# A change to a kernel

A Trainium2 kernel in Tile. Each change is traced through the code before it is run; then its result is given, and at the end why.

## The inputs

From the reference program:

~~~python
kernel_name = 'mk_prb_d1_jaxref_r2_1632b0'
~~~

The reference program's inputs, by name, type and shape:

~~~text
L0_attn_x: float32 [8, 1024, 512]
L0_attn_wq: float32 [512, 16, 32]
L0_attn_wk: float32 [512, 16, 32]
L0_attn_wv: float32 [512, 16, 32]
L0_attn_wo: float32 [512, 512]
L0_attn_omega: float32 [128, 32]
L0_attn_ln1_g: float32 [512]
L0_attn_ln1_b: float32 [512]
L0_attn_w1: float32 [512, 2048]
L0_attn_b1: float32 [2048]
L0_attn_w2: float32 [2048, 512]
L0_attn_b2: float32 [512]
L0_attn_ln2_g: float32 [512]
L0_attn_ln2_b: float32 [512]
L0_ffn_W_r: float32 [512, 512]
L0_ffn_W_k: float32 [512, 512]
L0_ffn_W_v: float32 [512, 512]
L0_ffn_mu_r: float32 [512]
L0_ffn_mu_k: float32 [512]
~~~

## The kernel

This version passes the check below.

~~~python
import heapq
import math
from contextlib import ExitStack
from itertools import islice
import concourse.bass as bass
import concourse.tile as tile
from concourse import mybir
from concourse._compat import with_exitstack
F32 = mybir.dt.float32
F16 = mybir.dt.float16
I32 = mybir.dt.int32
AF = mybir.ActivationFunctionType
ALU = mybir.AluOpType
AX = mybir.AxisListType
PSUM = bass.MemoryType.PSUM
DRAM = bass.MemoryType.DRAM
NB, S, D = 8, 1024, 512
H, HK, M = 16, 32, 128
FF = 2048
NG = 4
BLK = 512
XO = 16
NBK = NB * S // BLK
SX = 4.0
SW = 256.0
SV = 4.0
SU = 16.0
SG = 16.0
SKA = 4.0
KSC = 32.0 ** -0.25
EPSP = 0.375
LNA = math.log(EPSP / (1e-6 * 128.0 ** 0.5))
ZSUM = 2.0 ** 8
BF16 = mybir.dt.bfloat16
QLO = ['p', 'v', 'p', 'v']
BF16 = mybir.dt.bfloat16
NU = NB * 8
KPOOL = {"v", "skk", "e2", "ekh", "ekl", "kvp0", "kvp1", "kvp2", "kvp3", "kvb0", "kvb1", "kvb2", "kvb3",
         "xt", "nbL", "mvL", "mxk", "bik", "nsqk", "kvr", "kvz", "eps"}
CPOOL = {"xb", "mx4", "xs", "df", "xm", "kr", "rsg"}
QPOOL = {"xq", "skq", "eq", "pq", "nm", "rc", "ot", "oT", "mxq", "biq", "nsqq", "zq", "epq", "w1s"}
U2_BUFS = 6
WPOOL = {"v": 4, "q": 1}
LASTF = 10
CM0 = 6
TK = 72.55
TQ = 72.6
TC = 78.8
TM = 81.6
QT = (0.68, 0.77, 0.86, 0.95)
QDT = (0.27, 0.49)
QDF = (0.45, 0.75)
QF = (0.10, 0.30, 0.52, 0.90)
@with_exitstack
def block_kernel(ctx, tc, x, wq, wk, wv, wo, om3, ln1_g, ln1_b, w1, b1, w2, b2,
                 ln2_g, ln2_b, wr, wkk, wvv, mu_r, mu_k, out):
    nc = tc.nc
    dram = ctx.enter_context(tc.tile_pool(name="dram", bufs=1, space=DRAM))
    xn_d = [dram.tile([128, D], F32, name=f"xnd{i}") for i in range(NB * 8)]
    xt_d = [dram.tile([128, 2, 4, BLK], F16, name=f"xtd{i}") for i in range(NBK)]
    w1_d = [dram.tile([128, 2, 4, 128], F16, name=f"w1d{i}") for i in range(16)]
    w2_d = [dram.tile([128, 2, 512], F16, name=f"w2d{i}") for i in range(16)]
    z_d = [dram.tile([128, NG, 2, 4, 33], F16, name=f"zd{i}") for i in range(NB)]
    ep_d = [dram.tile([128, NG, 4, 33], F32, name=f"epd{i}") for i in range(NB)]
    ff_d = [dram.tile([128, D], F32, name=f"ffd{i}") for i in range(NB * 8)]
    pmm = ctx.enter_context(tc.tile_pool(name="pmm", bufs=2, space=PSUM))
    mem = {"n": 0}
    def mmt(shape, name):
        mem["n"] += 1
        if "px" in mem and mem["n"] % 3 == 0:
            return mem["px"].tile(shape, F32, name=name, tag="mm")
        return pmm.tile(shape, F32, name=name, tag="mm")
    wp = ctx.enter_context(tc.tile_pool(name="wA", bufs=1))
    sp = ctx.enter_context(tc.tile_pool(name="spA", bufs=2))
    low = ExitStack()
    early = ExitStack()
    proj = ExitStack()
    last = ExitStack()
    qctx = ExitStack()
    mctx = ExitStack()
    pools = {}
    P = {}
    pin = {"pe": None}
    def open_k():
        pools["wk"] = early.enter_context(tc.tile_pool(name="wK", bufs=1, side="right"))
        pools["k"] = early.enter_context(tc.tile_pool(name="spK", bufs=2, side="right"))
    def open_c():
        pools["wc"] = low.enter_context(tc.tile_pool(name="wC", bufs=1))
        pools["c"] = low.enter_context(tc.tile_pool(name="spC", bufs=2))
    def open_q():
        early.close()
        pools["wq"] = qctx.enter_context(tc.tile_pool(name="wQ", bufs=1, side="right"))
        pools["q"] = qctx.enter_context(tc.tile_pool(name="spQ", bufs=2, side="right"))
    def open_m():
        low.close()
        pools["wm"] = mctx.enter_context(tc.tile_pool(name="wM", bufs=1))
        pools["m"] = mctx.enter_context(tc.tile_pool(name="spM", bufs=2))
    def open_p():
        mem["px"] = proj.enter_context(tc.tile_pool(name="pmx", bufs=1, space=PSUM))
        pac = proj.enter_context(tc.tile_pool(name="pac", bufs=1, space=PSUM))
        ppj = proj.enter_context(tc.tile_pool(name="ppj", bufs=2, space=PSUM, side="right"))
        P["pj"] = (ppj, "pj", [128, 2, 4, 128])
        P["ac"] = (pac, "ac", [128, 512])
        mem["ac"] = pst("kac", "ac")
    def after(ins, name):
        tc.add_manual_dep(
            ins, name, mybir.DependencyInfo(mybir.DependencyClass.NoSync, mybir.DependencyReason.DATA),
            reason="issue order",
        )
    def chained(key, r):
        if key in pin:
            if pin[key]:
                after(r.ins, pin[key])
            pin[key] = r.ins.name
        return r
    def mm(*a, **k):
        return chained("pe", nc.tensor.matmul(*a, **k))
    def mm3(ps, stat, mov, sel_s, sel_m):
        n = 0
        for c in range(4):
            for a, w in ((0, 0), (0, 1), (1, 0)):
                mm(ps, sel_s(stat[a], c), sel_m(mov[w], c), start=(n == 0), stop=(n == 11))
                n += 1
    def tail_banks():
        for key in ("act", "dve", "gps", "spq"):
            pin[key] = None
        proj.close()
        del mem["px"]
        pS = last.enter_context(tc.tile_pool(name="pS", bufs=2, space=PSUM, reuse_waits="tile"))
        P["pj"] = (pS, "pS", [128, 1, 4, 128])
        P["ac"] = (pS, "pS", [128, 512])
        mem["acc"] = mctx.enter_context(
            tc.tile_pool(name="pacc", bufs=4, space=PSUM, side="right", reuse_waits="tile")
        )
    def end_banks():
        last.close()
        mem["pw"] = mctx.enter_context(tc.tile_pool(name="pw", bufs=2, space=PSUM, reuse_waits="tile"))
    def st(shape, dt, name, bufs=2, tag=None):
        tag = tag or name
        pool = pools["k"] if tag in KPOOL else pools["c"] if tag in CPOOL else pools["q"] if tag in QPOOL else sp
        return pool.tile(shape, dt, name=name, tag=tag, bufs=bufs)
    def sm_(shape, dt, name, bufs=2, tag=None):
        return pools["m"].tile(shape, dt, name=name, tag=tag or name, bufs=bufs)
    def pst(name, k):
        pool, tag, shape = P[k]
        return pool.tile(shape, F32, name=name, tag=tag)
    def pac_t(name, n, pat=None, at=None, **kw):
        t = pst(name, "ac")[:, 0:n] if at is None else mem["ac"][:, at:at + n]
        return t.rearrange(pat, **kw) if pat else t
    class Pinned:
        def __init__(self, eng, key):
            self.eng, self.key = eng, key
            pin[key] = None
        def __getattr__(self, nm):
            f = getattr(self.eng, nm)
            return lambda *a, **k: chained(self.key, f(*a, **k))
    dve, act, gps, spq = (
        Pinned(nc.vector, "dve"), Pinned(nc.scalar, "act"), Pinned(nc.gpsimd, "gps"), Pinned(nc.sync, "spq")
    )
    def us(t):
        return t / 15.4
    MM3 = 2.56
    def slot_pe(j):
        q = j + 8
        o = 2 if j % 4 in (1, 2) and 0 < j < 59 else 0
        f = j < 4 * NBK
        return [(0.0, MM3 * f), (2.56, MM3 * f), (5.12, MM3 * (j > 0)), (7.68, 0.6 * (q - 1 < NU)),
                (8.28, MM3 * (q + 1 < NU)), (10.84, MM3 * f), (13.4, 0.6 * (q - 1 < NU)), (14.0, MM3 * o),
                (16.56, MM3 * f), (19.12, 0.22 * (q < NU)), (19.34, MM3 * (j > 0)), (21.9, 0.22 * (q < NU)),
                (22.12, MM3 * f), (24.68, 0.22 * (q < NU)), (24.9, MM3 * f), (27.46, 0.22 * (q < NU))]
    warps = {}
    def warp(j, t):
        while t >= 27.68:
            j, t = j + 1, t - 27.68
        if j not in warps:
            r, tab = 0.0, []
            for a, d in slot_pe(j):
                d = max(d, 0.02)
                tab.append((a, r, d))
                r += d
            warps[j] = tab, r
        tab, ln = warps[j]
        a, r, d = [e for e in tab if e[0] <= t + 1e-6][-1]
        nx = min([e[0] for e in tab if e[0] > t + 1e-6], default=27.68)
        return TM + j + (r + (t - a) / (nx - a) * d) / ln
    def Y(j, t):
        return 0 if j is None else (warp(j, t),)
    def stats(pool, t, mv, tag, bufs=2):
        bst = pool.tile([128, 6], F32, name="bst" + tag, tag="bst" + tag, bufs=bufs)
        dve.bn_stats(bst, t)
        dve.bn_aggr(mv, bst)
    def rsqrt(pool, mv, eps, tag, scale=1.0, bufs=2):
        n = mv.shape[1]
        def sm(nm):
            return pool.tile([128, n], F32, name=nm + tag, tag=nm + tag, bufs=bufs)
        v = sm("va")
        dve.tensor_scalar(v, mv[:, :, 1], eps, None, ALU.add)
        y = sm("rs")
        yi = y.bitcast(I32)
        dve.tensor_scalar(yi, v.bitcast(I32), 1, None, ALU.logical_shift_right)
        dve.tensor_scalar(yi, yi, -1, 0x5F3759DF, ALU.mult, ALU.add)
        w = sm("nw")
        dve.tensor_tensor(w, v, y, ALU.mult)
        dve.tensor_tensor(w, w, y, ALU.mult)
        dve.scalar_tensor_tensor(w, w, -10.0 / 3.0, w, ALU.add, ALU.mult)
        dve.scalar_tensor_tensor(y, w, 5.0, y, ALU.add, ALU.mult)
        kap = -3.0 * scale / 16.0
        dve.scalar_tensor_tensor(w, v, kap * 9.0 / 64.0, y, ALU.mult, ALU.mult)
        dve.tensor_tensor(w, w, y, ALU.mult)
        dve.scalar_tensor_tensor(y, w, -3.0 * kap, y, ALU.add, ALU.mult)
        return y
    def ln_stats(pool, ts, eps, tag, scale=1.0, bufs=2):
        n = len(ts)
        mv = pool.tile([128, n, 2], F32, name="mv" + tag, tag="mv" + tag, bufs=bufs)
        for i, t in enumerate(ts):
            stats(pool, t, mv[:, i, :], tag, bufs)
        y = rsqrt(pool, mv, eps, tag, scale, bufs)
        return [(mv[:, i, 0:1], y[:, i:i + 1]) for i in range(n)]
    ones16 = wp.tile([128, 128], F16)
    gps.memset(ones16, 1.0)
    zmean = wp.tile([128, 128], BF16)
    gps.memset(zmean, 1.0 / ZSUM)
    epsc = wp.tile([128, 1], F32)
    gps.memset(epsc, EPSP)
    lnac = wp.tile([128, 1], F32)
    gps.memset(lnac, LNA)
    oms = wp.tile([96, 128], F16)
    mur = wp.tile([128, 4], F32)
    muk = wp.tile([128, 4], F32)
    def consts():
        o3 = sp.tile([96, 128], F32, tag="e", bufs=4, name="o3")
        spq.dma_start(out=o3, in_=om3)
        omf = sp.tile([96, 128], F16, tag="e", bufs=4, name="omf")
        act.activation(omf, o3, AF.Copy, scale=SU)
        oml = sp.tile([96, 128], F16, tag="e", bufs=4, name="oml")
        dve.scalar_tensor_tensor(oml, o3, SU, omf, ALU.mult, ALU.subtract)
        dve.tensor_copy(oms[0:64, :], omf[0:64, :])
        dve.tensor_copy(oms[64:96, :], oml[64:96, :])
        spq.dma_start(out=mur, in_=mu_r)
        spq.dma_start(out=muk, in_=mu_k)
    W = {}
    WSRC = {"v": wv, "k": wk, "q": wq, "fk": wkk, "fr": wr, "fv": wvv, "o": wo}
    def load_w(nm):
        pool = pools["wk"] if nm in "vk" else wp if nm == "q" else pools["wq"] if nm == "o" else pools["wc"]
        wh = pool.tile([128, 4, 512], F16, name="wh" + nm)
        wl = pool.tile([128, 4, 512], F16, name="wl" + nm)
        W[nm] = (wh, wl)
        n = 4 if nm == "v" else 2
        for c0 in range(0, 4, n):
            sts = []
            for c in range(c0, c0 + n):
                t = sp.tile([128, 512], F32, name="wst", tag="e", bufs=4)
                spq.dma_start(out=t, in_=WSRC[nm][c * 128:(c + 1) * 128, :])
                sts.append(t)
            yield 0.35
            for c, t in zip(range(c0, c0 + n), sts):
                act.activation(wh[:, c, :], t, AF.Copy, scale=SW)
                if nm in WPOOL and c < WPOOL[nm]:
                    act.activation(t, t, AF.Copy, scale=SW)
                    gps.tensor_tensor(wl[:, c, :], t, wh[:, c, :], ALU.subtract)
                else:
                    dve.scalar_tensor_tensor(wl[:, c, :], t, SW, wh[:, c, :], ALU.mult, ALU.subtract)
                yield 0.1
    xblk = {}
    xbt = {}
    xst = {}
    xts = {}
    xmv = {}
    vt = {}
    stk = {}
    kst = {}
    nrm = {}
    qst = {}
    kvp = {}
    kvz = {}
    ots = {}
    zq = {}
    xq = {}
    def Lx(i):
        xt = xts[i] = st([128, D], F32, "xt", 6)
        spq.dma_start(out=xt, in_=x[i * 128:(i + 1) * 128, :])
    def Ls(i):
        n, k = divmod(i, 4)
        if k == 0:
            xmv[n] = st([128, 4, 2], F32, "mvL", 2)
        stats(pools["k"], xts[i], xmv[n][:, k, :], "L")
    def Lr(n):
        mv = xmv[n]
        y = rsqrt(pools["k"], mv, 1e-5, "L", SX)
        nb = st([128, 4], F32, "nbL", 2)
        dve.scalar_tensor_tensor(nb, mv[:, :, 0], -1.0, y, ALU.mult, ALU.mult)
        xst[n] = (nb, y)
    def Ln(b, j):
        blk = j // 4
        i = b * 8 + j
        if j % 4 == 0:
            xb = st([128, 2, 4, XO + BLK], F16, "xb", 3)
            if blk == 0:
                gps.memset(xb[:, :, :, XO - 1:XO], 0.0)
            else:
                gps.tensor_copy(
                    xb[:, :, :, XO - 1:XO], xbt[b, blk - 1][:, :, :, XO + BLK - 1:XO + BLK]
                )
            xbt[b, blk] = xb
            xblk[b, blk] = (xb[:, 0], xb[:, 1])
        xb = xbt[b, blk]
        tt = slice((j % 4) * 128 + XO, (j % 4) * 128 + XO + 128)
        xt = xts.pop(i)
        nb, rs = xst[i // 4]
        act.activation(xt, xt, AF.Identity, bias=nb[:, i % 4:i % 4 + 1], scale=rs[:, i % 4:i % 4 + 1])
        yield us(0.65)
        hl = st([128, 2, D], F16, "u2", U2_BUFS)
        act.copy(hl[:, 0, :], xt)
        yield us(0.75)
        gps.tensor_tensor(hl[:, 1, :], xt, hl[:, 0, :], ALU.subtract)
        yield us(2.6)
        spq.dma_start(
            out=xb[:, :, :, tt], in_=hl.rearrange("p z (c k) -> p (z c) k", c=4), transpose=True
        )
        spq.dma_start(out=xn_d[i], in_=xt)
    def xstore(b, blk):
        spq.dma_start(out=xt_d[b * 2 + blk], in_=xbt[b, blk][:, :, :, XO:XO + BLK])
    def V(b, j):
        xp = xblk[b, j // 4]
        tt = slice((j % 4) * 128 + XO, (j % 4) * 128 + XO + 128)
        ps = mmt([128, 512], "psv")
        mm3(ps, xp, W["v"], lambda t, c: t[:, c, tt], lambda t, c: t[:, c, :])
        p3 = ps.rearrange("p (h k) -> p h k", h=H)
        sc = SV / (SX * SW)
        yield us(2.7)
        v = st([128, H, 65], F16, "v", 7)
        vt[b, j] = v
        gps.memset(v[:, :, 32:33], 1.0)
        act.activation(v[:, :, 0:32], p3, AF.Copy, scale=sc)
        yield us(2.3)
        dve.scalar_tensor_tensor(v[:, :, 33:65], p3, sc, v[:, :, 0:32], ALU.mult, ALU.subtract)
    def Lq(b, u):
        blk = u // NG
        xq[b, blk] = st([128, 2, 4, BLK], F16, "xq", 1)
        spq.dma_start(out=xq[b, blk], in_=xt_d[b * 2 + blk])
    def Lz(b):
        z = st([128, NG, 2, 4, 33], F16, "zq", 2)
        spq.dma_start(out=z, in_=z_d[b])
        ep = st([128, NG, 4, 33], F32, "epq", 2)
        spq.dma_start(out=ep, in_=ep_d[b])
        zq[b] = (z, ep)
    def proj_a(kind, b, u, j=None):
        blk, g = divmod(u, NG)
        ps = mmt([128, 512], "psu")
        gs = slice(g * 128, (g + 1) * 128)
        if kind == "k":
            mov, tsl = xblk[b, blk], slice(XO, XO + BLK)
        else:
            t = xq[b, blk]
            mov, tsl = (t[:, 0], t[:, 1]), slice(0, BLK)
        mm3(ps, W[kind], mov, lambda t, c: t[:, c, gs], lambda t, c: t[:, c, tsl])
        sc = KSC * SU / (SX * SW)
        yield us(2.65) if kind == "k" else Y(j, 10.9)
        u2 = st([128, 2, BLK], F16, "u2", U2_BUFS)
        act.activation(u2[:, 0, :], ps, AF.Copy, scale=sc)
        yield us(1.2) if kind == "k" else Y(j, 11.6)
        dve.scalar_tensor_tensor(u2[:, 1, :], ps, sc, u2[:, 0, :], ALU.mult, ALU.subtract)
        yield us(1.2) if kind == "k" else Y(j, 12.5)
        ud = dram.tile([128, 2, BLK], F16, name="ud", tag="ud" + kind, bufs=8)
        spq.dma_start(out=ud, in_=u2)
        stk[kind, b, u] = ud
        uT = st([128, 2, 4, 128], F16, "u2", U2_BUFS)
        spq.dma_start(out=uT, in_=u2.rearrange("p z (t k) -> p (z t) k", t=4), transpose=True)
        nrm[kind, b, u] = uT
    def norm(kind, b, u, j=None):
        uT = nrm[kind, b, u]
        uu = st([128, 4, 4, 32], F32, "e", 4)
        gps.tensor_tensor(uu.rearrange("p t h k -> p t (h k)"), uT[:, 0], uT[:, 1], ALU.add)
        uu = uu.rearrange("p t h k -> p (t h) k")
        yield us(4.0) if kind == "k" else Y(j, 27.68 + 7.2)
        act.activation(uu, uu, AF.Square, scale=1.0 / SU)
        yield us(5.0) if kind == "k" else Y(j, 27.68 + 9.6)
        sq = st([128, 16], F32, "sq")
        dve.tensor_reduce(sq, uu, AX.X, ALU.add)
        nsq = st([128, 16], F32, "nsq" + kind, 3)
        if kind == "k":
            yield us(1.2)
            act.activation(nsq, sq, AF.Identity, scale=-0.5, bias=lnac)
        else:
            dve.tensor_scalar(nsq, sq, -0.5, LNA, ALU.mult, ALU.add)
        nrm[kind, b, u] = nsq
    def proj_l(kind, b, u):
        ud = stk[kind, b, u]
        sk = st([96, 4, BLK], F16, "sk" + kind, 2)
        for r, z in ((0, 0), (32, 1), (64, 0)):
            spq.dma_start(
                out=sk[r:r + 32, :, :], in_=ud[:, z, :].rearrange("(j k) t -> k j t", j=4)
            )
        stk[kind, b, u] = sk
    def KB(b, u, p):
        sk, nsq = stk["k", b, u], nrm["k", b, u]
        e = st([128, 2, 4, 128], F32, "e2", 2)
        pj = pst("pj", "pj")
        for w in range(2):
            for h in range(4):
                mm(
                    pj[:, w, h, :], sk[:, h, (p * 2 + w) * 128:(p * 2 + w + 1) * 128], oms, start=True, stop=True
                )
        yield us(1.0)
        mx = st([128, 8], F32, "mxk", 4)
        dve.tensor_reduce(mx, pj.rearrange("p w h m -> p (w h) m"), AX.X, ALU.max)
        yield us(1.3)
        bi = st([128, 8], F32, "bik", 4)
        dve.scalar_tensor_tensor(bi, mx, -1.0 / (SU * SU), nsq[:, p * 8:p * 8 + 8], ALU.mult, ALU.add)
        yield us(1.5 if p == 0 else 4.4)
        for w in range(2):
            for h in range(4):
                act.activation(
                    e[:, w, h, :], pj[:, w, h, :], AF.Exp, bias=bi[:, w * 4 + h:w * 4 + h + 1],
                    scale=1.0 / (SU * SU),
                )
            yield us(1.45)
        eh = st([128, 2, 4, 128], F16, "ekh", 3)
        el = st([128, 2, 4, 128], F16, "ekl", 3)
        act.activation(eh, e, AF.Identity, bias=epsc)
        yield us(5.5)
        dve.scalar_tensor_tensor(el, e, EPSP, eh, ALU.add, ALU.subtract)
        kst[b, u, p] = (eh, el)
    def KC(b, u):
        blk, g = divmod(u, NG)
        ac = pac_t("ackv", 260, "p (h k) -> p h k", at=0, h=4)
        for t in range(4):
            eh, el = kst[b, u, t // 2]
            v = vt[b, blk * 4 + t]
            for h in range(4):
                hh = g * 4 + h
                mm(
                    ac[:, h, :], eh[:, t % 2, h, :], v[:, hh, :], start=(t == 0 and h == 0), stop=False,
                    skip_group_check=True,
                )
                mm(
                    ac[:, h, 0:33], el[:, t % 2, h, :], v[:, hh, 0:33], start=False,
                    stop=(t == 3 and h == 3), skip_group_check=True,
                )
        yield us(2.5)
        if blk == 0:
            kp = st([128, 4, 65], F32, f"kvp{g}", 1)
            dve.tensor_copy(kp, ac)
            kvp[b, g] = kp
        else:
            kt = kvp[b, g]
            dve.tensor_tensor(kt, kt, ac, ALU.add)
        if blk:
            zb = st([128, 4], BF16, f"kvb{g}", 1)
            dve.tensor_copy(zb, kt[:, :, 32:33].rearrange("p h o -> p (h o)"))
            yield us(0.9)
            gps.tensor_tensor(kt[:, :, 0:32], kt[:, :, 0:32], kt[:, :, 33:65], ALU.add)
            kvz[b, g] = (kt, zb)
    def KD(b, g):
        kt, zb = kvz[b, g]
        sm = pac_t("acs", 4, at=500)
        mm(sm, zmean, zb, start=True, stop=True)
        yield us(8.6)
        rz = st([128, 4], F32, "kvr", 2)
        dve.reciprocal(rz, sm)
        eng = gps if b < NB - 1 else dve
        if b < NB - 1:
            yield us(0.6)
        kn = kt[:, :, 0:33]
        eng.tensor_tensor(kn, kn, rz[:, :, None].to_broadcast([128, 4, 33]), ALU.mult)
        z = st([128, 2, 4, 33], F16, "kvz", 2)
        eng.tensor_copy(z[:, 0], kn)
        eng.tensor_tensor(z[:, 1], kn, z[:, 0], ALU.subtract)
        kvz[b, g] = z
    def KE(b, g):
        z = kvz[b, g]
        sm = pac_t("acs", 132, "p (h k) -> p h k", at=320, h=4)
        mm(sm, ones16, z[:, 0], start=True, stop=False)
        mm(sm, ones16, z[:, 1], start=False, stop=True)
        yield us(1.3)
        ep = st([128, 4, 33], F32, "eps", 2)
        act.activation(ep, sm, AF.Copy, scale=EPSP)
        yield us(2.5)
        spq.dma_start(out=z_d[b][:, g], in_=z)
        spq.dma_start(out=ep_d[b][:, g], in_=ep)
    mixd = {}
    kact = {}
    rr = {}
    def mix(bk, p, m0, m1):
        def to(share):
            return (m0 + share * (m1 - m0),)
        b, blk = divmod(bk, 2)
        hh, ll = xblk[b, blk]
        mixd.setdefault(bk, {})
        xm = {nm: st([128, 2, BLK], F32, "xm", 2) for nm in "kr"}
        o = XO - 1
        for w in range(2):
            c = p * 2 + w
            xs = st([128, BLK + 1], F32, "xs", 1)
            gps.tensor_tensor(xs, hh[:, c, o:o + BLK + 1], ll[:, c, o:o + BLK + 1], ALU.add)
            yield to(0.07 + 0.36 * w)
            df = st([128, BLK], F32, "df", 1)
            gps.tensor_tensor(df, xs[:, 1:BLK + 1], xs[:, 0:BLK], ALU.subtract)
            for nm, mu, f in (("k", muk, 0.21), ("r", mur, 0.28)):
                yield to(f + 0.36 * w)
                dve.scalar_tensor_tensor(
                    xm[nm][:, w], df, mu[:, c:c + 1], xs[:, 0:BLK], ALU.mult, ALU.add
                )
            yield to(0.36 + 0.36 * w)
        cs = slice(p * 2, p * 2 + 2)
        for nm, f in (("k", 0.81), ("r", 0.97)):
            if p == 0:
                mixd[bk][nm] = st([128, 2, 4, BLK], F16, "mx4", 4)
            m = mixd[bk][nm]
            act.copy(m[:, 0, cs, :], xm[nm])
            yield to(f)
            dve.tensor_tensor(m[:, 1, cs, :], xm[nm], m[:, 0, cs, :], ALU.subtract)
            yield to(f + 0.03)
    def ffn_k(bk, d):
        if d == 0:
            kact[bk] = st([128, 2, 4, BLK], F16, "kx4", 4, "mx4")
        k4 = kact[bk]
        m = mixd[bk]["k"]
        ps = mmt([128, BLK], "psk")
        ds = slice(d * 128, (d + 1) * 128)
        mm3(ps, W["fk"], (m[:, 0], m[:, 1]), lambda t, c: t[:, c, ds], lambda t, c: t[:, c, :])
        yield us(3.2)
        kr = st([128, BLK], F32, "kr", 2)
        act.activation(kr, ps, AF.Relu, scale=SKA ** 0.5 / (SX * SW))
        yield us(0.8)
        act.activation(kr, kr, AF.Square)
        yield us(0.8)
        act.copy(k4[:, 0, d, :], kr)
        yield us(0.8)
        gps.tensor_tensor(k4[:, 1, d, :], kr, k4[:, 0, d, :], ALU.subtract)
    def ffn_r(bk, t):
        m = mixd[bk]["r"]
        ps = mmt([128, 512], "psr")
        tt = slice(t * 128, (t + 1) * 128)
        mm3(ps, (m[:, 0], m[:, 1]), W["fr"], lambda a, c: a[:, c, tt], lambda a, c: a[:, c, :])
        yield us(3.2)
        r = st([128, 512], F32, "rsg", 2)
        act.activation(r, ps, AF.Tanh, scale=0.5 / (SX * SW))
        rr[bk, t] = r
    def ffn_o(bk, t):
        k4 = kact[bk]
        ps = mmt([128, 512], "psf")
        tt = slice(t * 128, (t + 1) * 128)
        mm3(ps, (k4[:, 0], k4[:, 1]), W["fv"], lambda a, c: a[:, c, tt], lambda a, c: a[:, c, :])
        yield us(3.2)
        r = rr[bk, t]
        dve.scalar_tensor_tensor(r, r, 1.0, ps, ALU.add, ALU.mult)
        yield us(4.2)
        spq.dma_start(out=ff_d[bk * 4 + t], in_=r)
    def QB(b, u, t, j=None):
        if t == 0:
            qst[b, u] = []
        p = (19.12, 21.9, 24.68, 27.46)[t]
        sk, nsq = stk["q", b, u], nrm["q", b, u]
        e = st([128, 4, 128], F32, "e", 4)
        pj = pst("pj", "pj")[:, 0]
        for h in range(4):
            mm(pj[:, h, :], sk[:, h, t * 128:(t + 1) * 128], oms, start=True, stop=True)
        yield Y(j, p + 0.3)
        mx = st([128, 4], F32, "mxq", 4)
        dve.tensor_reduce(mx, pj, AX.X, ALU.max)
        yield Y(j, p + 1.05)
        bi = st([128, 4], F32, "biq", 4)
        dve.scalar_tensor_tensor(bi, mx, -1.0 / (SU * SU), nsq[:, t * 4:t * 4 + 4], ALU.mult, ALU.add)
        yield Y(j, p + 1.3)
        for h in range(4):
            act.activation(e[:, h, :], pj[:, h, :], AF.Exp, bias=bi[:, h:h + 1], scale=1.0 / (SU * SU))
        eq = st([128, 2, 4, 128], F16, "eq", 3)
        act.copy(eq[:, 0], e)
        yield Y(j, p + (3.9 if t == 0 else 3.1))
        eng = dve if QLO[t] == "v" else gps
        eng.tensor_tensor(eq[:, 1], e, eq[:, 0], ALU.subtract)
        yield Y(j, p + (5.3 if t == 0 else 4.2))
        pq = st([128, 2, 4, 128], F16, "pq", 4)
        spq.dma_start(out=pq, in_=eq.rearrange("p z h m -> p (z h) m"), transpose=True)
        qst[b, u].append(pq)
    def QD(b, u, p, j=None):
        blk, g = divmod(u, NG)
        zt, et = zq[b]
        z, ep = zt[:, g], et[:, g]
        if p == 0:
            ots[b, u] = st([128, 4, 128], F32, "ot", 2)
        ot = ots[b, u]
        ac = pac_t("acn", 264, "p (w h k) -> p w h k", w=2, h=4)
        for w in range(2):
            pq = qst[b, u][p * 2 + w]
            for h in range(4):
                for a, c in ((0, 0), (0, 1), (1, 0)):
                    mm(
                        ac[:, w, h, :], pq[:, a, h, :], z[:, c, h, :], start=(a + c == 0), stop=(a == 1),
                        skip_group_check=True,
                    )
        yield Y(j, (8.4, 14.05)[p])
        nm = st([128, 2, 4, 33], F32, "nm", 2)
        dve.tensor_tensor(
            nm.rearrange("p w h k -> p w (h k)"),
            ac.rearrange("p w h k -> p w (h k)"),
            ep.rearrange("p h k -> p (h k)")[:, None, :].to_broadcast([128, 2, 132]),
            ALU.add,
        )
        rc = st([128, 8], F32, "rc", 3)
        dve.reciprocal(rc, nm[:, :, :, 32:33].rearrange("p w h o -> p (w h o)"))
        dve.tensor_tensor(
            ot[:, p * 2:p * 2 + 2, :].rearrange("p w (h k) -> p (w h) k", h=4),
            nm[:, :, :, 0:32].rearrange("p w h k -> p (w h) k"),
            rc[:, :, None].to_broadcast([128, 8, 32]),
            ALU.mult,
        )
    def QE(b, u, j=None):
        ot = ots[b, u]
        o2 = st([128, 2, 4, 128], F16, "u2", U2_BUFS)
        act.copy(o2[:, 0], ot)
        yield Y(j, 16.5)
        gps.tensor_tensor(o2[:, 1], ot, o2[:, 0], ALU.subtract)
        yield Y(j, 18.0)
        oT = st([128, 2, 4, 128], F16, "oT", 6)
        spq.dma_start(out=oT, in_=o2.rearrange("p z t k -> p (z t) k"), transpose=True)
        ots[b, u] = (oT[:, 0], oT[:, 1])
    x1T = {}
    x1s = {}
    gel = {}
    accs = {}
    w1t = {}
    cst = {}
    w2t = {}
    def bvec(src, name):
        t = pools["wm"].tile([128, D], F32, name=name, tag=name, bufs=1)
        spq.dma_start(out=t, in_=src[None, :].to_broadcast([128, D]))
        cst[name] = t
    def mlp_consts():
        bvec(ln1_g, "g1")
        bvec(ln1_b, "be1")
        b1t = cst["b1"] = pools["wm"].tile([128, 16], F32, name="b1t")
        spq.dma_start(out=b1t, in_=b1)
        bvec(b2, "bb2")
        w2t[0] = pools["wm"].tile([128, 16, 512], F16, name="w2h")
        w2t[1] = pools["wm"].tile([128, 16, 512], F16, name="w2l")
    def split_mlp(k):
        fc = k // 2
        stg = st([128, 512], F32, "e", 4)
        if k % 2 == 0:
            src = w1[:, fc * 128:(fc + 1) * 128].rearrange("(c p) k -> p c k", p=128)
            dst = w1_d[fc].rearrange("p z c k -> p z (c k)")
            spq.dma_start(out=stg.rearrange("p (c k) -> p c k", c=4), in_=src)
        else:
            dst = w2_d[fc]
            spq.dma_start(out=stg, in_=w2[fc * 128:(fc + 1) * 128, :])
        yield us(4.5)
        hl = st([128, 2, 512], F16, "u2", U2_BUFS)
        act.activation(hl[:, 0], stg, AF.Copy, scale=SW)
        yield us(0.8)
        act.activation(stg, stg, AF.Copy, scale=SW)
        yield us(0.8)
        gps.tensor_tensor(hl[:, 1], stg, hl[:, 0], ALU.subtract)
        yield us(4.0)
        spq.dma_start(out=dst, in_=hl)
    def get_w1(n, fc):
        t = w1t[n, fc] = st([128, 2, 4, 128], F16, "w1s", 4)
        spq.dma_start(out=t, in_=w1_d[fc])
    def load_w2(fc):
        for z in range(2):
            spq.dma_start(out=w2t[z][:, fc, :], in_=w2_d[fc][:, z])
    XSC = SV * SW
    xns = {}
    def Ln2(i):
        xns[i] = sm_([128, D], F32, "xn", 2)
        spq.dma_start(out=xns[i], in_=xn_d[i])
    def O(n, t, tev=None):
        b, blk = divmod(n, 2)
        i = n * 4 + t
        xn = xns.pop(i)
        ps = mmt([128, 512], "pso")
        o4 = [[ots[b, blk * 4 + c][z] for c in range(4)] for z in range(2)]
        mm3(ps, o4, W["o"], lambda a, c: a[c][:, t, :], lambda t, c: t[:, c, :])
        yield 0 if tev is None else (tev,)
        x1 = sm_([128, D], F32, "x1", 11)
        dve.scalar_tensor_tensor(x1, xn, XSC / SX, ps, ALU.mult, ALU.add)
        x1s.setdefault(n, []).append(x1)
    def bstat(key, n, t):
        k = t % 2 if key == "P" else t
        if k == 0:
            xmv[key, n] = pools["m"].tile(
                [128, 2 if key == "P" else 4, 2], F32, name="mv" + key, tag="mv" + key, bufs=2
            )
        stats(pools["m"], x1s[n][t] if key == "P" else fins[n, t], xmv[key, n][:, k, :], key)
    def rstat(key, n, t0):
        mv = xmv[key, n]
        y = rsqrt(pools["m"], mv, 1e-6 * (XSC * XSC if key == "P" else 1.0), key, bufs=2)
        for k in range(mv.shape[1]):
            ms[key, n, t0 + k] = (mv[:, k, 0:1], y[:, k:k + 1])
    ms = {}
    def pre(n, t, ts=None):
        def at_(k):
            return 0 if ts is None else (ts[k],)
        if t == 0:
            x1T[n] = sm_([128, 2, 4, BLK], F16, "x1b", 2)
        tt = slice(t * 128, (t + 1) * 128)
        x1 = x1s[n][t]
        mean, rs = ms["P", n, t]
        dve.scalar_tensor_tensor(x1, x1, mean, cst["g1"], ALU.subtract, ALU.mult)
        yield at_(0)
        dve.scalar_tensor_tensor(x1, x1, rs, cst["be1"], ALU.mult, ALU.add)
        yield at_(1)
        hl = st([128, 2, D], F16, "u2", U2_BUFS)
        act.activation(hl[:, 0, :], x1, AF.Copy, scale=SX)
        yield at_(2)
        dve.scalar_tensor_tensor(hl[:, 1, :], x1, SX, hl[:, 0, :], ALU.mult, ALU.subtract)
        yield at_(3)
        spq.dma_start(
            out=x1T[n][:, :, :, tt], in_=hl.rearrange("p z (c k) -> p (z c) k", c=4), transpose=True
        )
        gps.tensor_tensor(x1, x1, cst["bb2"], ALU.add)
    def mlp1(n, fc):
        j, k = 4 * n + fc // 4, fc % 4
        if "pw" in mem and fc % 2:
            ps = mem["pw"].tile([128, BLK], F32, name="psw1", tag="w1")
        else:
            ps = mmt([128, BLK], "psw0")
        w, xt = w1t[n, fc], x1T[n]
        mm3(ps, (w[:, 0], w[:, 1]), (xt[:, 0], xt[:, 1]), lambda a, c: a[:, c, :], lambda a, c: a[:, c, :])
        yield Y(j, (2.7, 5.3, 13.5, 19.2)[k])
        g = sm_([128, BLK], F32, "g", 2)
        act.activation(g, ps, AF.Gelu, scale=1.0 / (SX * SW), bias=cst["b1"][:, fc:fc + 1])
        yield Y(j, (4.2, 6.0, 15.2, 23.2)[k])
        if n == NBK - 1 and fc >= LASTF:
            gg = st([128, 2, BLK], F16, "gg", 6, "oT")
        else:
            gg = sm_([128, 2, BLK], F16, "gg", 5)
        dve.tensor_scalar(gg[:, 0], g, SG, None, ALU.mult)
        dve.scalar_tensor_tensor(gg[:, 1], g, SG, gg[:, 0], ALU.mult, ALU.subtract)
        gel[n, fc] = gg
    def mlp2(n, fc, ts=range(4)):
        gg = gel[n, fc]
        for t in ts:
            if fc == 0:
                accs[n, t] = mem["acc"].tile([128, 512], F32, name="acc", tag="acc")
            a = accs[n, t]
            tt = slice(t * 128, (t + 1) * 128)
            mm(a, gg[:, 0, tt], w2t[0][:, fc, :], start=(fc == 0), stop=False)
            mm(a, gg[:, 0, tt], w2t[1][:, fc, :], start=False, stop=False)
            mm(a, gg[:, 1, tt], w2t[0][:, fc, :], start=False, stop=(fc == 15))
    fins = {}
    def fin_a(n, t):
        y = x1s[n][t]
        dve.scalar_tensor_tensor(y, accs[n, t], 1.0 / (SG * SW), y, ALU.mult, ALU.add)
        fins[n, t] = y
    def fin_s(n, t):
        (ms["F", n, t],) = ln_stats(pools["m"], [fins[n, t]], 1e-6, "G", bufs=2)
    def fin_b(n, t, ts):
        y = fins[n, t]
        i = n * 4 + t
        f = sm_([128, 512], F32, "xf", 3)
        spq.dma_start(out=f, in_=ff_d[i])
        xi = sm_([128, 512], F32, "xf", 3)
        spq.dma_start(out=xi, in_=x[i * 128:(i + 1) * 128, :])
        yield (ts[0],)
        gps.tensor_tensor(xi, xi, cst["be2"], ALU.add)
        yield (ts[1],)
        dve.scalar_tensor_tensor(xi, f, 0.5 / (SKA * SW), xi, ALU.mult, ALU.add)
        yield (ts[2],)
        mean, rs = ms["F", n, t]
        dve.scalar_tensor_tensor(y, y, mean, cst["g2"], ALU.subtract, ALU.mult)
        yield (ts[3],)
        dve.scalar_tensor_tensor(y, y, rs, xi, ALU.mult, ALU.add)
        yield (ts[4],)
        spq.dma_start(out=out[i * 128:(i + 1) * 128, :], in_=y)
    ev = []
    def at(tau, f, *a):
        ev.append((tau, len(ev), f, a))
    def unpin():
        for key in ("act", "dve", "gps", "spq"):
            pin.pop(key, None)
    def final(n):
        bvec(ln2_g, "g2")
        bvec(ln2_b, "be2")
    open_k()
    open_c()
    open_p()
    at(-8.0, load_w, "v")
    at(-3.2, load_w, "k")
    at(-3.6, consts)
    for nm, tau in (("fk", 1.6), ("fr", 3.2), ("fv", 4.8)):
        at(tau, load_w, nm)
    for i in range(NU):
        b, u = divmod(i, 8)
        at(i - 5 + us(0.5) if i > 5 else -9, Lx, i)
        at(i - 4 + us(4.9) if i > 3 else -7, Ls, i)
        if u % 4 == 0:
            at(i - 1 + us(7.3) if i else -6, Lr, i // 4)
        at(i + us(5.6) if i > 3 else -5 + 0.1 * i, Ln, b, u)
        if u % 4 == 3:
            at(i + 1.5, xstore, b, u // 4)
        at(i + 3 + us(9.45), V, b, u)
        at(i + 4 + us(2.56), proj_a, "k", b, u)
        at(i + 4 + us(10.6), proj_l, "k", b, u)
        at(i + 4 + us(12.6), norm, "k", b, u)
        at(i + 5 + us(9.0), KB, b, u, 0)
        at(i + 5 + us(14.56), KB, b, u, 1)
        at(i + 7 + us(7.7), KC, b, u)
        if u >= 4:
            at(i + 8 + us(2.53), KD, b, u - 4)
            at(i + 9 + us(7.65 if b < NB - 1 else 2.6), KE, b, u - 4)
    GR = [("k", 0), ("k", 1), ("k", 2), ("k", 3), ("r", 0), ("r", 1), ("o", 0), ("o", 1), ("r", 2),
          ("r", 3), ("o", 2), ("o", 3)]
    spots = [c + us(o) for c in range(CM0, CM0 + 72) for o in (0.0, 5.12, 12.0)]
    spots = [t for k, t in enumerate(spots) if k % 9 != 8]
    for bk in range(NBK):
        for k, (nm, a) in enumerate(GR):
            tau = spots[bk * 12 + k]
            if k == 0:
                m0 = max(4 * bk + 3.95, tau - 4.5)
                m1 = max((m0 + tau - 0.3) / 2, tau - 2.4)
                at(m0, mix, bk, 0, m0, m1)
                at(m1, mix, bk, 1, m1, tau - 0.3)
            at(tau, {"k": ffn_k, "r": ffn_r, "o": ffn_o}[nm], bk, a)
    for k in range(32):
        at(12.3 + 1.5 * k, split_mlp, k)
    at(TK, unpin)
    at(TK, open_q)
    at(TQ - 4.95, load_w, "q")
    at(TQ + 2.05, load_w, "o")
    for i in range(NU):
        b, u = divmod(i, 8)
        s, j = TQ + i, i - 9
        if j < 0:
            e = 0.45 if i else 0
            if u % NG == 0:
                at(s + 0.30 - e, Lq, b, u)
            at(s + 0.31 - e, proj_a, "q", b, u)
            at(s + 0.32 - e, proj_l, "q", b, u)
            at(s + 0.96 - e, norm, "q", b, u)
        else:
            if u % NG == 0:
                at(warp(j - 1, 11.0) if j else s - 0.4, Lq, b, u)
            at(warp(j, 8.28), proj_a, "q", b, u, j)
            at(warp(j, 15.6), proj_l, "q", b, u)
            at(warp(j, 18.0), norm, "q", b, u, j)
        if u == 0:
            at(s + 1.05, Lz, b)
        for t in range(4):
            if j + 1 < 0:
                at(s + 1 + QF[t], QB, b, u, t)
            else:
                at(warp(j + 1, (19.12, 21.9, 24.68, 27.46)[t]), QB, b, u, t, j + 1)
        for p in range(2):
            if j + 2 < 0:
                at(s + 2 + QDF[p], QD, b, u, p)
            else:
                at(warp(j + 2, (7.68, 13.4)[p]), QD, b, u, p, j + 2)
        if j + 2 < 0:
            at(s + 2.80, QE, b, u)
        else:
            at(warp(j + 2, 15.4), QE, b, u, j + 2)
    at(TC, open_m)
    at(TC, mlp_consts)
    at(TM - 0.05, tail_banks)
    at(warp(4 * NBK - 5, 0.0) - 0.001, end_banks)
    at(warp(3, 0.0), final, 0)
    for n in range(NBK):
        for t in range(4):
            if n == 0:
                tau = TQ + 6.5 + 0.3 * (t // 2) + 0.01 * (t % 2)
                at(tau - 0.001, Ln2, t)
                at(tau, O, n, t)
                at(TQ + 7.2 + 0.02 * t, bstat, "P", n, t)
                if t % 2:
                    at(TQ + 7.21 + 0.02 * t, rstat, "P", n, t - 1)
                at(TQ + 7.3 + 0.15 * t, pre, n, t)
            else:
                j = 4 * n - 3 + t // 2
                w = t % 2
                at(warp(j, 6.0 + 0.3 * w), Ln2, n * 4 + t)
                at(warp(j, 14.0 + 1.28 * w), O, n, t, warp(j, 15.33 + 1.26 * w))
        j = 4 * n
        if n:
            at(warp(j - 3, 16.0), bstat, "P", n, 0)
            at(warp(j - 3, 17.4), bstat, "P", n, 1)
            at(warp(j - 2, 7.2), rstat, "P", n, 0)
            at(warp(j - 2, 10.4), pre, n, 0, [warp(j - 2, t) for t in (12.4, 14.3, 15.7, 17.5)])
            at(warp(j - 2, 13.1), pre, n, 1, [warp(j - 2, t) for t in (15.9, 16.8, 18.3, 19.3)])
            at(warp(j - 2, 17.6), bstat, "P", n, 2)
            at(warp(j - 2, 20.4), bstat, "P", n, 3)
            at(warp(j - 1, 1.2), rstat, "P", n, 2)
            at(warp(j - 1, 3.4), pre, n, 2, [warp(j - 1, t) for t in (7.0, 7.1, 12.7, 13.3)])
            at(warp(j - 1, 10.4), pre, n, 3, [warp(j - 1, t) for t in (12.1, 12.2, 16.4, 17.6)])
        for fc in range(16):
            s = j + fc // 4
            k = fc % 4
            tau = warp(s, (0.0, 2.56, 10.84, 16.56)[k])
            if n == 0:
                at(tau - 1.0 if fc > 3 else TM - 5.0 + fc, get_w1, n, fc)
                at(tau - 0.8, load_w2, fc)
            else:
                at(warp(s - 1, (2.9, 5.4, 13.8, 19.4)[k]), get_w1, n, fc)
            at(tau, mlp1, n, fc)
            if n == NBK - 1 and fc >= LASTF:
                continue
            at(warp(s, 22.12) if k == 0 else warp(s, 24.9) if k == 1 else warp(s + 1, (5.12, 19.34)[k - 2]),
               mlp2, n, fc)
        if n < NBK - 1:
            for t in range(4):
                at(warp(j + 4, 20.2 + 0.65 * t), fin_a, n, t)
                at(warp(j + 5, (1.3, 7.2, 10.5, 12.7)[t]), bstat, "F", n, t)
            at(warp(j + 5, 20.4), rstat, "F", n, 0)
            for t, c in enumerate((
                (18.0, 24.6, 26.6, 28.9, 29.7, 30.6),
                (30.0, 43.0, 48.2, 49.0, 55.36 + 24.4, 55.36 + 25.5),
                (10.0, 18.0, 20.4, 26.0, 26.7, 28.0),
                (25.6, 27.7, 28.9, 34.9, 38.1, 39.2),
            )):
                w = [min(warp(j + (5, 5, 7, 7)[t], v), TM + 4 * NBK - 0.01 + 0.001 * k) for k, v in enumerate(c)]
                at(w[0], fin_b, n, t, w[1:])
        else:
            for t in range(4):
                e = TM + 4 * n + 4.0 + 0.1 * t
                for fc in range(LASTF, 16):
                    at(e, mlp2, n, fc, (t,))
                at(e, fin_a, n, t)
                at(e, fin_s, n, t)
                at(e, fin_b, n, t, (e,) * 5)
    todo = [(tau, k, f, a) for tau, k, f, a in ev]
    heapq.heapify(todo)
    seq = len(ev)
    while todo:
        tau, k, f, a = heapq.heappop(todo)
        g = f(*a) if callable(f) else f
        if g is not None:
            d = next(g, None)
            if d is not None:
                heapq.heappush(todo, (d[0] if isinstance(d, tuple) else tau + d, seq, g, ()))
                seq += 1
    last.close()
    mctx.close()
    qctx.close()
_INS = [
    "x", "wq", "wk", "wv", "wo", "om3", "ln1_g", "ln1_b", "w1", "b1", "w2", "b2",
    "ln2_g", "ln2_b", "wr", "wkk", "wvv", "mu_r", "mu_k",
]
def kernel(**inputs):
    import numpy as np
    import concourse.bacc as bacc
    from concourse.bass_utils import run_bass_kernel_spmd
    a = {k: np.asarray(v) for k, v in inputs.items()}
    A = lambda n: a["L0_attn_" + n]
    Fn = lambda n: a["L0_ffn_" + n]
    data = {
        "x": A("x").reshape(NB * S, D),
        "wq": A("wq").reshape(D, D),
        "wk": A("wk").reshape(D, D),
        "wv": A("wv").reshape(D, D),
        "wo": A("wo"),
        "om3": np.concatenate([A("omega").T] * 3, axis=0),
        "ln1_g": A("ln1_g"),
        "ln1_b": A("ln1_b"),
        "w1": A("w1"),
        "b1": A("b1").reshape(16, 128).T,
        "w2": A("w2"),
        "b2": A("b2"),
        "ln2_g": A("ln2_g"),
        "ln2_b": A("ln2_b"),
        "wr": Fn("W_r").T,
        "wkk": Fn("W_k").T,
        "wvv": Fn("W_v").T,
        "mu_r": Fn("mu_r").reshape(4, 128).T,
        "mu_k": Fn("mu_k").reshape(4, 128).T,
    }
    nc = bacc.Bacc("TRN2", target_bir_lowering=False, num_devices=1)
    arrays, args = {}, []
    for name in _INS:
        v = np.ascontiguousarray(data[name])
        arrays[f"in_{name}"] = v
        args.append(
            nc.dram_tensor(f"in_{name}", v.shape, mybir.dt.from_np(v.dtype), kind="ExternalInput").ap()
        )
    args.append(nc.dram_tensor("out_0", (NB * S, D), F32, kind="ExternalOutput").ap())
    with tile.TileContext(nc, schedule_with_timeline_sim=True) as tc:
        block_kernel(tc, *args)
    r = run_bass_kernel_spmd(nc, [arrays], core_ids=[0])
    return r.results[0]["out_0"].reshape(NB, S, D)
~~~

## The check

Each version is built for the chip and then run in the instruction-level simulator with its race detector on. The run must end, and the outputs must be finite and agree with the reference within bounds. A version can fail by a data race, a semaphore race, a deadlock, NaN or inf, wrong values, a read of memory that it has not written, or a refusal by the build. The simulator fills memory that was never written with NaN and refuses most reads of bytes that still belong to an earlier tile. Tile gives a tile its slot at its first write; tiles of one tag take their slots in the order in which the code first writes them, while other ready work may be reordered; a deadlock over slots is found when the kernel is built. The race detector takes semaphore waits and drains, with what follows from them, as order. Queue order serves between TensorE's matmuls and transposes, except in the row-tile case below; on another engine it does not order a compute instruction's write after an earlier compute instruction's read, whatever the distance. It also counts as data races, when nothing orders them, two engines on one PSUM bank and 32-partition quadrant, reads included; two matmuls from different row tiles of one tiling mode into one bank and quadrant; and two Pool instructions in which different Q7 cores both read or both write the same 16 partitions, the cores being counted from each operand's start partition. A wait on an engine's compute instruction covers its earlier compute instructions. Most reads of SBUF or PSUM bytes last written under another tensor's name are refused, padding included.

## Change 1, to the kernel above

~~~diff
--- before.py
+++ after.py
@@ -802,16 +802,21 @@
             at(i + 9 + us(7.65 if b < NB - 1 else 2.6), KE, b, u - 4)
     GR = [("k", 0), ("k", 1), ("k", 2), ("k", 3), ("r", 0), ("r", 1), ("o", 0), ("o", 1), ("r", 2),
           ("r", 3), ("o", 2), ("o", 3)]
-    spots = [c + us(o) for c in range(CM0, CM0 + 72) for o in (0.0, 5.12, 12.0)]
-    spots = [t for k, t in enumerate(spots) if k % 9 != 8]
+    wide = [TQ + c + o for c in range(6) for o in (0.0, 0.15, 0.35, 0.5, 0.65, 0.8)]
+    wide = [t for t in wide if t < TC - 0.6]
+    spots = [c + us(o) for c in range(CM0, 62) for o in (0.0, 5.12, 12.0)]
+    spots = [spots[k * len(spots) // 144] for k in range(144)]
+    n = 48 - len(wide) - 5
+    spots += [c + us(12.0) for c in range(62, 67)] + [67 + 5.5 * k / n for k in range(n)] + wide
     for bk in range(NBK):
         for k, (nm, a) in enumerate(GR):
             tau = spots[bk * 12 + k]
             if k == 0:
-                m0 = max(4 * bk + 3.95, tau - 4.5)
-                m1 = max((m0 + tau - 0.3) / 2, tau - 2.4)
+                end = min(tau, 61.8) if bk == 12 else tau
+                m0 = max(4 * bk + 3.95, end - 4.5)
+                m1 = max((m0 + end - 0.3) / 2, end - 2.4)
                 at(m0, mix, bk, 0, m0, m1)
-                at(m1, mix, bk, 1, m1, tau - 0.3)
+                at(m1, mix, bk, 1, m1, end - 0.3)
             at(tau, {"k": ffn_k, "r": ffn_r, "o": ffn_o}[nm], bk, a)
     for k in range(32):
         at(12.3 + 1.5 * k, split_mlp, k)
~~~

### Trace

**Step 1. Hunks.** There is one hunk.
- - `spots` is rebuilt from two parts: a thinned 144-entry list and a 48-entry tail that ends in `wide`.
- For `bk == 12` the mix window is cut by `end = min(tau, 61.8)`; for other blocks `end = tau`.
- `mix` gets new `m0` and `m1`. Tags involved: `xb` (3), `xs` (1), `df` (1), `xm` (2), `mx4` (4), `kr`, `rsg`, and the PSUM tag `mm`. No shape, operand or address changes, only trace order.

**Step 2. Is the list long enough?** `NBK` = 16, so 192 entries are needed.
- `wide`: c = 0..4 gives 30 entries. c = 5 gives 77.6, 77.75, 77.95 and 78.1, all below 78.2. Total 34.
- `n` = 48 - 34 - 5 = 9.
- The base list holds 56*3 = 168 entries, and `k*168//144` reaches at most 166.
- Sum: 144 + 5 + 9 + 34 = 192. The largest index, 15*12+11 = 191, exists. The name `n` is rebound by later loops before its next use. No index fault.

**Step 3. Starting times.** `tau` of block bk for bk ≤ 11 is base entry 14*bk.
- bk 0: 6.0. bk 1: entry 14, 10 + 0.779 = 10.779. bk 10: entry 140, 52.779. bk 11: entry 154, 57.332.
- bk 12: 62.779, with `end` = 61.8.
- bk 13: tail index 12. Five singles, then k = 7: 67 + 5.5*7/9 = 71.278.
- bk 14: tail index 24, which is `wide[10]` = 73.6 + 0.65 = 74.25.
- bk 15: tail index 36, which is `wide[22]` = 75.6 + 0.65 = 76.25.

**Step 4. Does the `xb` ring of three still turn?** Block bk+3 takes block bk's slot at 4*(bk+3) + us(5.6), so the `gps` reads in `mix` must come before it.
- bk 12: m0 = 57.3, m1 = 59.4. The last `xs` read is at 59.4 + 0.36*2.1 = 60.156. `Ln(7, 4)` writes at 60.364. It holds.
- bk 11: m0 = 52.83, m1 = 54.93, last read 55.69 against 56.364. It holds.
- bk 10: last read about 51.13 against 52.364.
The `min(tau, 61.8)` is what keeps block 12 in time. Blocks 13 to 15 have no successor in the ring.

**Step 5. `mx4` at block 12.** `r` of block 12 is written at 57.3 + 0.84*2.1 = 59.06 and needs `k` of block 11 released. `ffn_k(11, 3)` sits at `spots[135]`, base entry 157, time 58.33. That is earlier. The `kx4` tile of block 12 needs `r` of block 11, whose last reader is at base entry 164, 60.78, before 62.78. This closes.

**Step 6. Do consecutive `mix` calls stay apart?** One call pair spans `tau - 4.5` to `tau - 0.3`, which is 4.2 units. The old `spots` put blocks 4.5 units apart, so the pairs never overlapped. The new distances are 71.278 to 74.25 (2.97) and 74.25 to 76.25 (2.0). Both are below 4.2, so the mixes of 13/14 and 14/15 overlap in trace order.

**Step 7. The 13/14 overlap by hand.**
Block 13:
- m0 = 66.778, m1 = 68.878, end of window 70.978, length 2.1.
- Second call, w = 1: `xs` is written at share 0.36, time 69.634.
- `gps.tensor_tensor(df, xs[:, 1:BLK + 1], ...)` is at share 0.43, time 69.781.
- The two `dve` reads of `xs` are at shares 0.57 and 0.64, times 70.075 and 70.222.

Block 14:
- m0 = max(59.95, 69.75) = 69.75. `mix(14, 0)` writes its first `xs` at 69.75 with `gps`.

The traced GpSimd order is therefore: `xs` of 13/w1 (69.634), `xs` of 14/w0 (69.75), `df` of 13/w1 (69.781).

**Step 8. What can that order do?** `xs = st([128, BLK + 1], F32, "xs", 1)` has one slot. The `xs` of block 14 may be written only after every accessor of block 13's w1 `xs` has finished. One of those accessors is the `df` subtraction at 69.781.

Question: can the scheduler issue that subtraction ahead of the blocked write? Both go through `Pinned(nc.gpsimd, "gps")`, and `chained` calls `after(r.ins, pin[key])`, so each depends on its predecessor. `unpin` runs only at `TK` = 72.55, so at 69.78 the chain is in force. The `df` of block 13 must follow `xs` of block 14 on the chain, while `xs` of block 14 must wait for the release that `df` belongs to. The cycle has two instructions on one engine, and no reordering elsewhere opens it.

**Step 9. Could rounding or a clamp undo the overlap?** The gap on each side is 0.116 and 0.031 units, far above float error. `min(tau, 61.8)` applies only to block 12, and the `4 * bk + 3.95` bound gives 59.95, which does not bind. The cycle stands.

**Step 10. The 14/15 overlap.** m0 of block 15 is 71.75, and m1 of block 14 is 71.85. `xs` of 15/w0 is written at 71.75. `xs` of 14 p1/w0 comes at 71.85, before the `df` of 15 at 71.75 + 0.07*2.1 = 71.897. The chain is still pinned, so a second cycle of the same form appears. `xm`, with two slots, is interleaved as well: four tiles of two calls are live together.

**Step 11. Remaining places.** In `mx4`, the first writes near 71.5 go k14 (71.26), r14 (71.51), then `kx4` of 13 (71.59). That last one must wait for `ffn_k(13, 3)` at 72.75. Nothing on its PE chain up to there waits for ACT work behind that write, and its own PSUM was already emptied by the Relu at 71.49, so this alone would be a stall rather than a cycle. `TC` = 78.8 for `open_m` lies after the last `wide` entry, 78.1, plus the `ffn_o` delays us(3.2)+us(4.2) = 0.48, giving 78.58. That closes.

**Step 12. Weighing.** Counts, indices and the `xb` ring hold. The single `xs` slot, together with the pinned GpSimd order, closes a cycle between block 13's `df` and block 14's `xs`, whatever the schedule. A slot deadlock is found at build time, before any value or race could be seen. The forecast is a deadlock.

Verdict before the run: it deadlocks (chance of passing: 3 in 100).

### Result

The version deadlocked.

~~~text
DeadlockException: Deadlock detected!
Tile xs_13638 (needed by I-13639, InstTensorTensor from kernel.py::156) is waiting for a slot of tag 'xs' (without tag= or offset=, a tile's tag is its name) of pool 'spC' (bufs=1); all of that tag's slots are held by xs_13622.
If the tiles on a line above must be live at the same time, raise bufs= for their tag or give some of them another tag.
  line 981, in kernel: with tile.TileContext(nc, schedule_with_timeline_sim=True) as tc:
~~~

## Trying a fix

Steps 7 and 8 found it: xs_13638 is likely block 14's `xs`, wanted by I-13639, and xs_13622 likely block 13's, holding the sole `xs` slot of `spC` (bufs=1). Step 10's pair needs the same cure: separate windows, with `r` copied after the previous block's last `ffn_k`.

~~~diff
--- before.py
+++ after.py
@@ -816,4 +816,6 @@
                 m0 = max(4 * bk + 3.95, end - 4.5)
                 m1 = max((m0 + end - 0.3) / 2, end - 2.4)
+                if bk > 13:
+                    m0, m1 = spots[bk * 12 - 12], spots[bk * 12 - 9] + 0.35
                 at(m0, mix, bk, 0, m0, m1)
                 at(m1, mix, bk, 1, m1, end - 0.3)
~~~

Block 14 mixes from 71.278 to 73.95, after block 13 ends at 70.978; block 15 from 74.25 to 75.95. In `mx4`, `r` of 14 comes at 72.81 after `ffn_k(13, 3)` at 72.75, and `r` of 15 at 74.96 after 74.75; each `kx4` finds a slot. No space is added. A fault hidden in the denser stretch after `unpin`, in PSUM or the query phase, is the remaining risk. Chance of passing: 83 in 100.

The patched version passed the check.

The run confirms that separate windows let the build finish and the check pass; the patched version was not run on a chip. The patch cures the fault. It gives up the overlap of neighbouring mixes: block 14 starts at 71.278 instead of 69.75, block 15 at 74.25 instead of 71.75. Wider starts in the tail of `spots`, which were not tried, would be another place to mend, but would take back part of the change.

## Why change 1 failed

The rule is a slot wait against a forced issue order: a write that needs a slot must not be chained ahead of the read that frees it. It comes from the one-slot `xs`, from `chained` and from the message. Before the change, block starts lay at least 4.332 units apart, more than the 4.2 units that a mix pair spans at most, so no pair met the next.

On a chip. The build stops while the instructions are being ordered, so no program exists and nothing reaches a chip.

The trace in hindsight. Steps 7 and 8 decided it.

Step 4 is false in "The last `xs` read is at 59.4 + 0.36*2.1 = 60.156". That time is the last read of `xb`, which writes `xs`; the last `xs` read is at 59.4 + 0.64*2.1 = 60.744. The ring check still holds, since it concerns `xb`.

Step 6's "The old `spots` put blocks 4.5 units apart" is true only on average: the starts alternate between about 4.332 and 4.668 units apart. Both exceed 4.2, so its conclusion stands.

In the patched version the windows of blocks 13, 14 and 15 are disjoint. The message confirms the slot wait on `xs`; no run showed the 14/15 cycle of step 10 or the `mx4` stall of step 11 by itself.

To carry over. When work is respaced in a time-ordered event list, compare each multi-step generator's span with the new distance between its starts. No access to a tile may be made to wait, on one pinned queue or through several, for a write that needs that tile's slot. An access that does not wait for that write may be traced after it.
